# A change to a kernel

A Trainium2 kernel in raw Bass. Each change is traced through the code before it is run; then its result is given, and at the end why.

## The inputs

From the reference program:

~~~python
kernel_name = 'mk_cond_seq_d4_seqx_r4_2d3fc2'
~~~

The reference program's inputs, by name, type and shape:

~~~text
x: float32 [8, 512, 256]
cond_2048: float32 [8, 512]
itok_S_0_1023: int32 [512]
mask_BxS_ik0: int32 [8, 512]
mask_BxSx1_fk1: float32 [8, 512, 1]
L0_cond_norm_scale: float32 [256]
L0_cond_norm_bias: float32 [256]
L0_cond_Wq: float32 [256, 256]
L0_cond_bq: float32 [256]
L0_cond_Wk: float32 [256, 256]
L0_cond_bk: float32 [256]
L0_cond_Wv: float32 [256, 256]
L0_cond_bv: float32 [256]
L0_cond_film_emb_W: float32 [512, 512]
L0_cond_film_emb_b: float32 [512]
L0_cond_film_norm_scale: float32 [256]
L0_cond_film_norm_bias: float32 [256]
L0_cond_film_out_W: float32 [256, 256]
L0_cond_film_out_b: float32 [256]
L1_cond_ln_g: float32 [256]
L1_cond_ln_b: float32 [256]
L1_cond_ada_w: float32 [768, 512]
L1_cond_ada_b: float32 [768]
L1_cond_in_proj_w: float32 [1024, 256]
L1_cond_conv_w: float32 [512, 4]
L1_cond_conv_b: float32 [512]
L1_cond_x_proj_w: float32 [96, 512]
L1_cond_dt_proj_w: float32 [512, 64]
L1_cond_dt_proj_b: float32 [512]
L1_cond_A_log: float32 [512, 16]
L1_cond_D_param: float32 [512]
L1_cond_out_proj_w: float32 [256, 512]
L2_cond_W_ada: float32 [512, 768]
L2_cond_b_ada: float32 [768]
L2_cond_gamma: float32 [256]
L2_cond_beta: float32 [256]
L2_cond_W_in: float32 [256, 1024]
L2_cond_conv_w: float32 [512, 1, 4]
L2_cond_conv_b: float32 [512]
L2_cond_W_xp: float32 [512, 96]
L2_cond_W_dt: float32 [64, 512]
L2_cond_b_dt: float32 [512]
L2_cond_A_log: float32 [512, 16]
L2_cond_D_param: float32 [512]
L2_cond_W_out: float32 [512, 256]
L3_cond_ln_w: float32 [256]
L3_cond_ln_b: float32 [256]
L3_cond_Wq: float32 [256, 256]
L3_cond_bq: float32 [256]
L3_cond_Wk: float32 [256, 256]
L3_cond_bk: float32 [256]
L3_cond_Wv: float32 [256, 256]
L3_cond_bv: float32 [256]
L3_cond_W_emb: float32 [512, 512]
L3_cond_b_emb: float32 [512]
L3_cond_ln2_w: float32 [256]
L3_cond_ln2_b: float32 [256]
L3_cond_W_out: float32 [256, 256]
L3_cond_b_out: float32 [256]
~~~

## The kernel

This version passes the check below. Parts that the changes do not touch are left out, as marked.

~~~python
from contextlib import ExitStack
import concourse.bass as bass
from concourse import mybir
P = 128
B, T, D = 8, 512, 256
TT, DC = T // P, D // P
DI, CH, N = 512, 4, 16
DTR, TAPS = 64, 4
E = 512
EC = E // P
NB = 2 * N
EPS = 1e-5
MASKED = -1e30
HEADS = (16, 8)
ATT, SSM = (0, 3), (1, 2)
HALVES = 2
HC = CH // HALVES
# ... lines 18 to 38 left out
ATT_PACK = (("wq", DC * D), ("wk", DC * D), ("wv", DC * D), ("wo", DC * D),
            ("norm_g", DC), ("norm_b", DC), ("film_g", DC), ("film_b", DC), ("emb_b", 2 * DC), ("heads", P))
SSM_PACK = (("w_in", DC * 2 * DI), ("w_x", CH * (DTR + NB)), ("w_dt", DI), ("w_out", CH * D), ("conv_w", CH * TAPS),
            ("conv_b", CH), ("dt_b", CH), ("a_log", CH * N), ("d_skip", CH),
            ("norm_g", DC), ("norm_b", DC), ("ada_b", 3 * DC))
PIECES = 3
CONST_PACK = (("ident", P), ("token", TT), ("cond", EC * B), ("ones", P), ("pick", PIECES))
# ... lines 46 to 51 left out
MOD_AT = {0: 0, 3: 2 * DC + TT, 1: 4 * DC + 2 * TT, 2: 6 * DC + 2 * TT}
MODS = 8 * DC + 2 * TT
GATES_AT = 64
ATT_NAMES = ("lead", "norm", "root", "xn", "turn0", "xT0", "turn1", "xT1", "k0", "kmax0", "kexp0", "k1", "kmax1",
             "kexp1", "q0", "qsub0", "qexp0", "q1", "qsub1", "qexp1", "v0", "vkeep0", "v1", "vkeep1", "kT0", "knat0",
             "kT1", "knat1", "qT0", "qcopy0", "qT1", "qcopy1", "mix", "matt", "y0", "ys0", "y1", "ys1", "ynorm",
             "yroot", "yn", "yT0", "hid0", "act0", "yT1", "hid1", "act1", "out0", "res0", "out1", "res1", "done")
PREP_NAMES = ("norm", "root", "xn", "turn", "xT", "x01", "xc01", "cv01", "th01", "u01", "x23", "xc23", "cv23", "th23",
              "u23", "xp", "dtr", "dt01", "soft", "z01", "zt01", "z23", "zt23", "last")
POST_NAMES = ("lead", "spread", "gw", "out0", "out1", "res", "gather0", "gather1", "add")
# ... lines 62 to 65 left out
ATT_STAGES = by_name(ATT_NAMES, {
# ... lines 67 to 76 left out
    "D": (5, 0, 2, 3, 5, 6, 0, 0, 1, 0, 2, 4, 1, 2, 11, 2, 4, 1, 2, 2, 6, 5, 0, 4, 2, 4, 0, 1, 4, 3, 6, 4, 0, 0, 4, 1,
          5, 4, 3, 3, 4, 2, 1, 0, 3, 3, 1, 4, 0, 6, 0, 1),
    "last": (1, 1, 9, 0, 38, 0, 14, 2, 8, 3, 24, 30, 6, 4, 5, 13, 8, 10, 13, 12, 4, 12, 28, 0, 13, 26, 7, 23, 3, 2, 9,
# ... lines 80 to 106 left out
POST_FILLS = (("gate", "out0", "gather0"), ("out1", "gather1"))
ATT_FILLS = ("turn0", "turn1", "k0", "k1", "q0", "q1", "v0", "v1", "kT0", "kT1", "qT0", "qT1", "mix", "y0", "y1", "yT0",
             "yT1", "out0", "out1")
ATTENTIONS = 2 * B
LONE_ATTENTIONS = (0, ATTENTIONS - 1)
def att_bank_counts():
    before, table = [0, 0, 0], {}
    for ai in range(ATTENTIONS):
        for n, what in enumerate(ATT_FILLS):
            b = n % 3 if ai in LONE_ATTENTIONS else 0
            table[ai, what] = b, before[b]
# ... lines 118 to 120 left out
def fill_at(names, what, preps, tails, posts):
    bank = 0 if what in names[0] else 1
    before = len(PREP_FILLS[bank]) * preps + len(TAIL_FILLS[bank]) * tails + len(POST_FILLS[bank]) * posts
    return bank, before + names[bank].index(what)
# ... lines 125 to 152 left out
def prep_fill(pi, what):
    return fill_at(PREP_FILLS, what, pi, pi, max(pi - 1, 0))
def tail_fill(si, what):
    return fill_at(TAIL_FILLS, what, si + 1, si, max(si - 1, 0))
def post_fill(qi, what):
    started = min(qi + 2, SCANS)
    return fill_at(POST_FILLS, what, started, started, qi)
# ... lines 160 to 165 left out
def att_kind(ai):
    if ai < 2:
        return ("first", "second")[ai]
    return "last" if ai == ATTENTIONS - 1 else "C" if ai == ATTENTIONS - 2 else "ABCD"[(ai - 2) % 4]
def prep_kind(pi):
    return pi % SLOTS if pi else "first"
class Walk:
    def __init__(self, stages):
# ... lines 174 to 177 left out
        self.start["end"] = at
    def to(self, name):
        while self.now < self.start[name]:
            self.now += 1
            yield
    def over(self, ticks, count, steps):
        passed, n = 0, 0
        for n, _ in enumerate(steps, 1):
            while passed < min(ticks - 1, ticks * n // count):
                passed += 1
                self.now += 1
                yield
        assert n == count, (n, count)
class Chain:
    def __init__(self, work, ticks, start, end):
        self.work, self.ticks, self.start, self.end, self.done = work, ticks, start, end, 0
    def until(self, unit):
        due = self.ticks if unit >= self.end else int(self.ticks * (unit - self.start) / (self.end - self.start))
# ... lines 196 to 198 left out
        if unit >= self.end:
# ... lines 200 to 223 left out
    ai = 2
    for p in range(PAIRS):
        at = (1 + 4 * p) * UNITS
        for n, (layer, s) in enumerate(((0, 0), (0, 1), (3, 0), (3, 1))):
# ... lines 228 to 239 left out
def bass_cond_seq(nc, x, out, mask_cols, keep_cols, mask_rows0, mask_rows3, order, const_pack, att_packs, ssm_packs,
# ... lines 241 to 244 left out
    with ctx:
# ... lines 246 to 266 left out
        ident = cw("ident")
# ... lines 268 to 270 left out
        bias_rows = sb("bias_rows", [P, 3 * D], BF16)
        right_rows = sb("right_rows", [P, T], BF16)
        qv_bias = {layer: bias_rows[at, :] for layer, at in pieces.items()}
        ones_rows = {layer: right_rows[at, 0:P] for layer, at in pieces.items()}
        key_bias, mask_and_ones = (r[64:64 + 2 * PIECES, 0:T] for r in (bias_rows, right_rows))
        permute = sb("permute", [P, TT, T])
        neg_half = sb("neg_half", [P, TT])
        mod_all = sb("mod_all", [P, B, MODS])
        neg_a = {layer: sw(layer, "a_log") for layer in SSM}
        kept = sb("kept", [P, 6, CH, T])
        u, zh, dt, dtu = [kept[:, 0], kept[:, 1]], [kept[:, 2], kept[:, 3]], kept[:, 4], kept[:, 5]
        x_next = [sb(f"x_next{s}", [P, TT, D]) for s in range(2)]
        x_res = [sb(f"x_res{s}", [P, TT, D]) for s in range(2)]
        prep_xn = [u[s][:, 0:2].rearrange("p c (t d) -> p (c t) d", d=D) for s in range(2)]
        prep_xnT = [zh[s][:, 2:4] for s in range(2)]
        gated_w = [zh[s][:, 0:2].rearrange("p c (t d) -> p (c t) d", d=D) for s in range(2)]
        unsorted = [zh[s][:, 2:4] for s in range(2)]
        gate_nat = sw(SSM[0], "w_dt")[on_gates, :].rearrange("p (l d) -> p l d", d=D)
        skip_diag = {layer: sb(f"skip_diag{layer}", [P, CH, P]) for layer in SSM}
# ... lines 290 to 293 left out
        att_norm, prep_norm = ({k: sb(f"{n}_{k}", [P, TT, w]) for k, w in (
            ("stats", 6), ("mv", 3), ("var_eps", 1), ("minus", 1), ("rstd", 1), ("shift", 1))} for n in ("att", "prep"))
        xn = sb("xn", [P, TT, D])
        xnT = sb("xnT", [P, DC, T])
        kexp = sb("kexp", [P, DC, T])
        v = sb("v", [P, TT, D])
        kneg, ksum, krec = (sb(n, [P, DC]) for n in ("kneg", "ksum", "krec"))
        qstat = sb("qstat", [P, TT * 16])
        att = sb("att", [P, DC, P])
        q, y = xn, v
        knat = xnT[:].rearrange("p c (t d) -> p (c t) d", d=D)
# ... lines 305 to 308 left out
        order_i, order_f = x_res[0][:, 0:2, :].rearrange("p t d -> p (t d)").bitcast(I32), x_res[1][:, 0:2, :].rearrange("p t d -> p (t d)")
        mask_i, keep_f = x_res[0][:, 2, 0:B * TT].bitcast(I32), x_res[0][:, 3, 0:B * TT]
# ... lines 311 to 314 left out
        rows_f = decay[:, 2:4, :].rearrange("p k t -> p (k t)")[:, 0:3 * D]
        rest_f = c_rows[:, 0:2, :].rearrange("p k t -> p (k t)")[:, 0:3 * D]
        high_b, mid_b = (c_rows[:, 2:4, :].rearrange("p k t -> p (k t)")[:, n * T:n * T + 3 * D // 2].bitcast(BF16) for n in range(2))
        gate_bias = b_rows[0:B, 0, :].rearrange("p (l d) -> p l d", d=D)
        flat = kept[:].rearrange("p s c t -> p (s c t)")
        dt_at = 4 * CH * T
        film_sb = {0: u[1].rearrange("p c t -> p (c t)"), 3: zh[1].rearrange("p c t -> p (c t)")}
        ada_sb = {1: state[:].rearrange("p k t -> p (k t)")[:, 0:EC * 3 * D], 2: flat[:, dt_at:dt_at + EC * 3 * D]}
# ... lines 323 to 332 left out
        s_x, s_out = sems("x_loaded", 2), sems("x_out_stored", 2)
# ... lines 334 to 346 left out
        def past(eng, sem_, count):
            if count > 0:
                eng.wait_ge(sem_, count)
# ... lines 350 to 365 left out
        def filled(eng, place):
            b, count = place
            eng.wait_ge(pb_full[b], count + 1)
            return pb[b], pb_taken[b]
# ... lines 370 to 376 left out
        def tap_count(pi, c, n):
            return (pi * CH + c // 2 * 2) * (TAPS - 2) + n * 2 + c % 2
        def att_filled(eng, ai, what):
            b, before = ATT_FILL[ai, what]
            eng.wait_ge(pa_full[b], before + 1)
            return att_banks[b], pa_taken[b]
        def att_bank(ai, what):
            b, _ = ATT_FILL[ai, what]
            return att_banks[b], pa_taken[b]
        def att_taken(eng, ai, *fills):
            for what in fills:
                b, before = ATT_FILL[ai, what]
                eng.wait_ge(pa_taken[b], before + 1)
        def before_attention(eng, ai):
            if ai > 0:
                att_taken(eng, ai - 1, "out0", "out1")
# ... lines 393 to 396 left out
        def halves(tile, h):
            return tile[:, 2 * h:2 * h + 2, :]
        def by_token(b):
            return b[:].rearrange("p (t d) -> p t d", d=D)
        block = ctx.enter_context(nc.Block())
        @block.sync
        def _(sp):
# ... lines 404 to 406 left out
            sp.dma_start(x_next[0][:], rows_by_tile(x[0])).then_inc(s_x[0], 16)
# ... lines 408 to 414 left out
            sp.dma_start(x_next[1][:], rows_by_tile(x[1])).then_inc(s_x[1], 16)
# ... lines 416 to 419 left out
            def used(si, g):
                first = si * UNITS + HC * g
                for k in range(first, first + HC):
                    if kind_of(k) == BESIDE:
                        past(sp, m_inject[BESIDE], nth(k))
                    if kind_of(k) == SPREAD:
                        past(sp, m_brow, nth(k))
            def feed(si, parity):
                for g in range(HALVES * N + 1):
# ... lines 429 to 435 left out
                    if g > 0:
                        slot, n = (g - 1) % ROWS, (g - 1) % N
                        past(sp, m_prod, si * UNITS + HC * (g - ROWS))
# ... lines 439 to 441 left out
            for s in range(2):
                sp.wait_ge(s_out[s], 16 * PAIRS)
        @block.gpsimd
        def _(pool):
# ... lines 446 to 450 left out
            def setup():
                yield from Walk(SETUP_STAGES).to("end")
# ... lines 453 to 458 left out
            def attention(ai, layer, s, b):
# ... lines 460 to 465 left out
                yield from w.to("end")
            def step_sizes(si, s, h):
# ... lines 468 to 470 left out
                past(pool, m_scan, si * UNITS - (HALVES - 1 - h) * HALF_UNITS)
                pool.tensor_tensor(dtu[:, c], dt[:, c], u[s][:, c], ALU.mult).then_inc(p_dtu, 1)
            def before(pi, layer, s, b):
# ... lines 474 to 479 left out
                yield from w.to("end")
            def tail(si, layer, s):
# ... lines 482 to 484 left out
                yield from w.to("end")
            def after(qi, layer, s, b):
                yield from Walk(POST_STAGES[qi % SLOTS]).to("end")
# ... lines 488 to 503 left out
            def fold(half, n, source, into):
                pool.wait_ge(m_prod, half * HALF_UNITS + (into + 1) * QUAD)
                pool.dma_start(quad_states(half, into), quad_states(half, source),
                               accum_op=ALU.add).then_inc(m_fold[n], 16)
# ... lines 508 to 520 left out
        def _(act):
            act.dma_start(att_sb[0][:], att_packs[0]).then_inc(s_att_w[0], 16)
            act.wait_ge(s_zero, 1)
            for n, layer in enumerate(ATT):
                for r in range(3):
                    act.dma_start(rows_f[pieces[layer], r * D:(r + 1) * D],
                                  att_rows[layer][r].partition_broadcast(PIECES)).then_inc(s_rows[layer], 16)
                act.dma_start(rows_f[key_pieces, n * D:(n + 1) * D],
# ... lines 529 to 536 left out
            def setup():
                w = Walk(SETUP_STAGES)
                for stage, layer in (("neg", 1), ("c3", 2)):
# ... lines 540 to 542 left out
                    for c in range(CH):
                        ins = act.activation(skip_diag[layer][:, c, :], ident, ACT.Copy, scale=sw(layer, "d_skip")[:, c:c + 1])
                    ins.then_inc(s_skip, 1)
                yield from w.to("end")
            def normed(norm, src, dst, root, k, done):
                act.wait_ge(root, k)
                for t in range(TT):
                    ins = act.activation(dst[:, t, :], src[:, t, :], ACT.Identity, scale=norm["rstd"][:, t, 0:1],
                                         bias=norm["shift"][:, t, 0:1])
                    if t == TT - 1:
                        ins.then_inc(done, 1)
                    yield
            def attention(ai, layer, s, b):
                stages = ATT_STAGES[att_kind(ai)]
                w = Walk(stages)
                src = x_next[s] if layer == 0 else x_res[s]
                at = ATT.index(layer)
                before_attention(act, ai)
                if layer == 0 and b >= 2:
                    for h in range(2):
                        taken(act, post_fill(2 * (b - s) - 4 + s, f"out{h}"))
                    act.dma_start(x_next[s][:], rows_by_tile(x[b])).then_inc(s_x[s], 16)
# ... lines 565 to 570 left out
                yield from w.over(stages["xn"], TT, normed(att_norm, src, xn, a_rstd, 2 * ai + 1, a_xn))
                for c in range(DC):
# ... lines 573 to 575 left out
                    pa, done = att_filled(act, ai, f"turn{c}")
                    act.activation(xnT[:, c, :], pa[:], ACT.Identity, scale=aw(layer, "norm_g")[:, c:c + 1],
                                   bias=aw(layer, "norm_b")[:, c:c + 1]).then_inc(done, 1)
                for c in range(DC):
# ... lines 580 to 582 left out
                    act.activation(kexp[:, c, :], pa[:], ACT.Exp, bias=kneg[:, c:c + 1],
                                   accum_out=ksum[:, c:c + 1]).then_inc(done, 1)
                yield from w.to("q0")
                for c in range(DC):
                    act.wait_ge(a_krec, ai + 1)
                    act.activation(kexp[:, c, :], kexp[:, c, :], ACT.Copy, scale=krec[:, c:c + 1]).then_inc(a_kn, 1)
                for h in range(2):
# ... lines 590 to 592 left out
                    act.activation(halves(q, h), by_token(pa), ACT.Exp).then_inc(done, 1)
                keep = mod_cols(b, MOD_AT[layer] + 2 * DC, TT)
                scale, shift = mod_cols(b, MOD_AT[layer], DC), mod_cols(b, MOD_AT[layer] + DC, DC)
                if b == 0:
                    act.wait_ge(s_mod[layer], 1)
                for h in range(2):
                    yield from w.to(f"vkeep{h}")
                    pa, done = att_filled(act, ai, f"v{h}")
                    for t in range(2 * h, 2 * h + 2):
                        ins = act.activation(v[:, t, :], pa[:, (t % 2) * D:(t % 2 + 1) * D], ACT.Copy,
                                             scale=keep[:, t:t + 1])
                    ins.then_inc(done, 1)
                for h in range(2):
                    yield from w.to(f"knat{h}")
                    pa, done = att_filled(act, ai, f"kT{h}")
                    act.activation(xnT[:, h, :], pa[:], ACT.Copy).then_inc(done, 1)
                for c in range(DC):
                    yield from w.to(f"qcopy{c}")
                    pa, done = att_filled(act, ai, f"qT{c}")
                    act.activation(qT[:, c, :], pa[:], ACT.Copy).then_inc(done, 1)
                yield from w.to("yn")
                yield from w.over(stages["yn"], TT, normed(att_norm, y, xn, a_rstd, 2 * ai + 2, a_xn))
                for c in range(DC):
                    yield from w.to(f"hid{c}")
# ... lines 617 to 622 stand in the diff
                    act.dma_start(rows_by_tile(out[b]), x_res[s][:]).then_inc(s_out[s], 16)
                yield from w.to("end")
            def soft(si, layer, h):
                for k, place in enumerate(dt_fills(si, h)):
                    at = h * HC + k
                    src, done = filled(act, place)
                    act.activation(dt[:, at, :], src[:], ACT.Softplus,
                                   bias=sw(layer, "dt_b")[:, at:at + 1]).then_inc(done, 1)
            def before(pi, layer, s, b):
                stages = PREP_STAGES[prep_kind(pi)]
                w = Walk(stages)
                src = x_next[s] if layer == 1 else x_res[s]
                yield from w.to("xn")
                yield from w.over(stages["xn"], TT, normed(prep_norm, src, prep_xn[s], p_rstd, pi + 1, p_xn))
                yield from w.to("xT")
                scale, shift = mod_cols(b, MOD_AT[layer], DC), mod_cols(b, MOD_AT[layer] + DC, DC)
                if b == 0:
                    act.wait_ge(s_mod[layer], 1)
                for c in range(DC):
                    bank_, done = filled(act, prep_fill(pi, f"turn{c}"))
                    act.activation(prep_xnT[s][:, c, :], bank_[:], ACT.Identity, scale=scale[:, c:c + 1],
                                   bias=shift[:, c:c + 1]).then_inc(done, 1)
                for first in (0, 2):
                    yield from w.to("xc01" if first == 0 else "xc23")
                    for c in range(first, first + 2):
                        bank_, _ = filled(act, prep_fill(pi, f"x{c}"))
                        act.activation(u[s][:, c, :], bank_[:], ACT.Identity, scale=tap(layer, c, TAPS - 1),
                                       bias=sw(layer, "conv_b")[:, c:c + 1]).then_inc(p_last_tap, 1)
# ... lines 651 to 655 left out
                past(act, p_flat, 16 * pi)
                bank_, done = filled(act, prep_fill(pi, "xp"))
                act.activation(x_dbl[:], bank_[0:DTR + NB, :], ACT.Copy).then_inc(done, 1)
                taken(act, prep_fill(pi, "xp"))
                past(act, m_prod, (pi - 1) * UNITS)
                act.dma_start(flat_rows[PARITY[layer, s]], x_dbl[DTR:DTR + NB, :]).then_inc(p_flat, 16)
                yield from w.to("soft")
                soft(pi, layer, 0)
                def silu_z(c):
                    bank_, done = filled(act, prep_fill(pi, f"z{c}"))
                    if c == 2:
                        act.wait_ge(pb_full[1], prep_fill(pi, "z3")[1] + 1)
                    act.activation(zh[s][:, c, :], bank_[:], ACT.Silu).then_inc(done, 1)
                yield from w.to("zt01")
                silu_z(0)
                silu_z(1)
                yield from w.to("zt23")
                silu_z(2)
                silu_z(3)
                yield from w.to("end")
            def tail(si, layer, s):
                w = Walk(TAIL_STAGES[si % SLOTS])
                yield from w.to("soft")
                soft(si, layer, 1)
                yield from w.to("end")
# ... lines 681 to 691 stand in the diff
                if n == 0:
                    taken(act, dt_fills(si, half)[c2])
                if g < BANKS:
                    act.wait_ge(s_neg_a, 2)
                    act.wait_ge(s_gate_nat, 2)
                past(act, m_scan, g - BANKS + 1)
                act.activation(mix_banks[g % BANKS][:], dt[:, c, :], ACT.Exp,
                               scale=neg_a[scan_of(si)[0]][:, c * N + n:c * N + n + 1]).then_inc(m_decay[BESIDE], 1)
            def b_row_in_bank(g):
                si, half, n, c2, c = split(g)
                row = half * N + n
                act.wait_ge(b_loaded[row % ROWS], 16 * (si * (HALVES * N // ROWS) + row // ROWS + 1))
                past(act, m_scan, g - BANKS + 1)
                act.activation(mix_banks[g % BANKS][:], b_rows[:, row % ROWS], ACT.Copy).then_inc(m_brow, 1)
            def decay_beside(g):
                si, half, n, c2, c = split(g)
                if n == 0:
                    taken(act, dt_fills(si, half)[c2])
                if nth(g) > DECAYS:
                    act.wait_ge(m_scan, spread_unit(nth(g) - DECAYS) + 1)
                act.activation(decay[:, nth(g) % DECAYS, :], dt[:, c, :], ACT.Exp,
# ... lines 713 to 722 left out
        def _(dve):
# ... lines 724 to 735 left out
            setup_link(dve.tensor_scalar(masks_f[:, 1], masks_f[:, 1], -1.0, 1.0, ALU.mult, ALU.add))
# ... lines 737 to 740 left out
            keep0, keep3 = (mod_all[:, :, MOD_AT[n] + 2 * DC:MOD_AT[n] + 2 * DC + TT] for n in ATT)
            setup_link(dve.tensor_scalar(keep0, mask_i.rearrange("p (b t) -> p b t", t=TT), 1.0, None, ALU.is_equal))
            setup_link(dve.tensor_scalar(keep0, keep0, -1.0, 1.0, ALU.mult, ALU.add))
            setup_link(dve.tensor_copy(keep3, keep_f.rearrange("p (b t) -> p b t", t=TT)))
            def bias_pieces():
# ... lines 746 to 750 left out
                for rows_ in (slice(0, 64), key_pieces):
                    setup_link(dve.tensor_scalar(bias_rows[rows_, :], high_b[rows_, :], cw("pick")[rows_, 0:1], None, ALU.mult))
                    for n, piece in ((1, mid_b), (2, rest_f)):
                        setup_link(dve.scalar_tensor_tensor(bias_rows[rows_, :], piece[rows_, :], cw("pick")[rows_, n:n + 1],
                                                            bias_rows[rows_, :], ALU.mult, ALU.add))
                dve.sem_inc(s_bias, 1)
            def modulation(layer):
                dve.wait_ge(s_cond_pe[layer], 1)
                is_att = layer in ATT
                bias = aw(layer, "emb_b") if is_att else sw(layer, "ada_b")[:, 0:2 * DC]
# ... lines 761 to 763 left out
                setup_link(dve.tensor_tensor(mod_raw[:], cond_banks[layer][:, 0:2 * DC * B].rearrange("p (m b) -> p m b", b=B),
                                             bias.unsqueeze(2).broadcast_to([P, 2 * DC, B]), ALU.add))
                at_scale, at_shift = (0, DC) if is_att else (DC, 0)
                for c in range(DC):
# ... lines 768 to 770 left out
                    setup_link(dve.tensor_scalar(to_s, sc, 1.0, g[:, c:c + 1], ALU.add, ALU.mult))
                    setup_link(dve.tensor_scalar(to_h, sc, 1.0, b[:, c:c + 1], ALU.add, ALU.mult))
                    setup_link(dve.tensor_tensor(to_h, to_h, sh, ALU.add))
                dve.sem_inc(s_mod[layer], 1)
            def setup():
                w = Walk(SETUP_STAGES)
                for layer in range(4):
                    yield from w.to(f"m{layer}")
                    modulation(layer)
                    if layer == 1:
# ... lines 781 to 783 left out
                        for t in range(TT):
                            ins = dve.tensor_scalar(permute[:, t, :], order_f, cw("token")[:, t:t + 1], None, ALU.is_equal)
# ... lines 786 to 791 left out
                for n, layer in enumerate(SSM):
                    dve.wait_ge(s_gate_pe, n + 1)
                    dve.tensor_tensor(gate_nat[:, n, :], gate_banks[n][0:B, 0:D], gate_bias[:, n, :],
                                      ALU.add).then_inc(s_gate_nat, 1)
                yield from w.to("end")
            def moments(norm, src, var, link):
                stats, mv = norm["stats"], norm["mv"]
                for t in range(TT):
                    ins = dve.bn_stats(stats[:, t, :], src[:, t, :])
                link(ins)
                for t in range(TT):
                    ins = dve.bn_aggr(mv[:, t, 0:2], stats[:, t, :])
                link(ins)
                dve.tensor_reduce(norm["var_eps"][:, :, 0], mv[:, :, 1:3], AX, ALU.add)
# ... lines 806 to 813 left out
            def attention(ai, layer, s, b):
# ... lines 815 to 817 left out
                width = D // heads
                link, count = chain(a_links, ai, ATT_LINKS)
                src = x_next[s] if layer == 0 else x_res[s]
# ... lines 821 to 823 left out
                past(dve, a_rstd, 2 * ai)
                if ai == 0:
                    dve.wait_ge(s_eps, 2)
                moments(att_norm, src, a_var, link)
                if ai == 0:
                    bias_pieces()
                for c in range(DC):
                    yield from w.to(f"kmax{c}")
                    pa, _ = att_filled(dve, ai, f"k{c}")
                    dve.tensor_reduce(kneg[:, c:c + 1], pa[:], AX, ALU.max, negate=True).then_inc(a_kmax, 1)
                yield from w.to("q0")
                att_taken(dve, ai, "k0", "k1")
                dve.reciprocal(krec[:], ksum[:]).then_inc(a_krec, 1)
                def grouped(pa):
                    return pa[:].rearrange("p (g w) -> p g w", w=width)
                qs = [qstat[:, h * 2 * heads:(h + 1) * 2 * heads] for h in range(2)]
                for h in range(2):
                    yield from w.to(f"qsub{h}")
                    pa, _ = att_filled(dve, ai, f"q{h}")
                    link(dve.tensor_reduce(qs[h], grouped(pa), AX, ALU.max))
                    dve.tensor_tensor(grouped(pa), grouped(pa), qs[h].unsqueeze(2).broadcast_to([P, 2 * heads, width]),
                                      ALU.subtract).then_inc(a_qsub, 1)
                yield from w.to("matt")
                pa, done = att_filled(dve, ai, "mix")
                link(dve.reciprocal(qstat[:, 0:TT * heads], pa[:, DC * P:DC * P + TT * heads]))
                dve.tensor_tensor(att[:], pa[:, 0:DC * P].rearrange("p (c n) -> p c n", c=DC),
                                  aw(layer, "heads").unsqueeze(1).broadcast_to([P, DC, P]), ALU.mult).then_inc(done, 1)
                for h in range(2):
                    yield from w.to(f"ys{h}")
                    pa, done = att_filled(dve, ai, f"y{h}")
                    dve.tensor_tensor(halves(y, h).rearrange("p t (g w) -> p (t g) w", w=width), grouped(pa),
                                      qs[h].unsqueeze(2).broadcast_to([P, 2 * heads, width]), ALU.mult).then_inc(done, 1)
# ... lines 856 to 865 stand in the diff
            def before(pi, layer, s, b):
                stages = PREP_STAGES[prep_kind(pi)]
                w = Walk(stages)
                link, count = chain(p_links, pi, PREP_LINKS)
                src = x_next[s] if layer == 1 else x_res[s]
                past(dve, p_rstd, pi)
                moments(prep_norm, src, p_var, link)
                for first in (0, 2):
                    yield from w.to("cv01" if first == 0 else "cv23")
                    for n in range(TAPS - 1):
                        k = TAPS - 2 - n
                        late = TAPS - 1 - k
                        for c in range(first, first + 2):
                            b_, _ = prep_fill(pi, f"x{c}")
                            if n == 0:
                                dve.wait_ge(p_last_tap, pi * CH + c + 1)
                            else:
                                dve.wait_ge(p_taps, tap_count(pi, c, n - 1) + 1)
                            dve.scalar_tensor_tensor(u[s][:, c, late:], pb[b_][:, 0:T - late], tap(layer, c, k),
                                                     u[s][:, c, late:], ALU.mult, ALU.add).then_inc(
                                                         pb_taken[b_] if k == 0 else p_taps, 1)
                yield from w.to("end")
                assert count[0] == PREP_LINKS, count
            def tail(si, layer, s):
                yield from Walk(TAIL_STAGES[si % SLOTS]).to("end")
            def after(qi, layer, s, b):
                stages = POST_STAGES[qi % SLOTS]
                w = Walk(stages)
                w_out = sw(layer, "w_out").rearrange("p (c n) -> p c n", c=CH)
                yield from w.to("gw")
# ... lines 896 to 914 stand in the diff
            def inject(g):
                si, half, n, c2, c = split(g)
                if n == 0:
                    dve.wait_ge(p_dtu, si * HALVES + half + 1)
                dve.wait_ge(m_brow, nth(g))
                row = mix_banks[g % BANKS]
                dve.tensor_tensor(row[:], dtu[:, c, :], row[:], ALU.mult).then_inc(m_inject[SPREAD], 1)
            def scan(g):
                st, mixed = state[:, g % STATES], mix_banks[g % BANKS][:]
                dve.wait_ge(m_decay[kind_of(g)], nth(g))
                dve.wait_ge(m_inject[kind_of(g)], nth(g))
                if kind_of(g) == BESIDE:
                    ins = dve.tensor_tensor_scan(st, mixed, st, 0.0, ALU.mult, ALU.add)
                else:
                    state_free(dve, g - STATES)
                    ins = dve.tensor_tensor_scan(st, decay[:, nth(g) % DECAYS], mixed, 0.0, ALU.mult, ALU.add)
                ins.then_inc(m_scan, 1)
            def gate(si, half, c2):
                layer, s = scan_of(si)
                c = half * HC + c2
                if c == 0:
                    taken(dve, prep_fill(si, "z2"))
                    taken(dve, prep_fill(si, "z3"))
                dve.wait_ge(m_sum, SUM_COUNT[BANK_SUMS[si * HALVES + half, c2][-1]])
# ... lines 939 to 952 left out
        def _(pe):
            pe.wait_ge(s_const, 16)
            def setup():
                w = Walk(SETUP_STAGES)
                def products(layer):
                    weights = film_sb[layer] if layer in ATT else ada_sb[layer]
                    for c in range(2 * DC):
                        for k in range(EC):
                            ins = pe.matmul(cond_banks[layer][:, c * B:(c + 1) * B], weights[:, k, c * P:(c + 1) * P],
# ... lines 962 to 965 left out
                def gates():
                    for n, layer in enumerate(SSM):
                        for k in range(EC):
                            ins = pe.matmul(gate_banks[n][0:B, 0:D], silu_c[:, k, :], ada_sb[layer][:, k, 2 * D:3 * D],
                                            start=(k == 0), stop=(k == EC - 1))
                            if k == EC - 1:
                                ins.then_inc(s_gate_pe, 1)
                            yield
                pe.wait_ge(s_silu, 1)
                for layer in range(4):
                    yield from w.to(f"c{layer}")
                    pe.wait_ge(s_cond_w[layer], 16)
                    if layer == 3:
                        pe.wait_ge(s_mod[0], 1)
                    yield from w.over(SETUP_STAGES[f"c{layer}"], 2 * DC * EC, products(layer))
                yield from w.to("gates")
                pe.wait_ge(s_mod[1], 1)
                pe.wait_ge(s_mod[2], 1)
                yield from w.over(SETUP_STAGES["gates"], 2 * EC, gates())
                yield from w.to("end")
            def attention(ai, layer, s, b):
                stages = ATT_STAGES[att_kind(ai)]
# ... lines 988 to 993 stand in the diff
                    past(pe, pa_taken[b_], before)
                    return att_banks[b_], pa_full[b_]
                def turn(what, src, c):
                    pa, done = free(what)
                    for t in range(TT):
                        ins = pe.transpose(pa[:, t * P:(t + 1) * P], src[:, t, c * P:(c + 1) * P], ident)
                    ins.then_inc(done, 1)
                def keys(e):
                    pa, done = free(f"k{e}")
                    for c in range(DC):
                        pe.matmul(pa[:], wt["wk"][:, c, e * P:(e + 1) * P], xnT[:, c, :], start=(c == 0), stop=False)
                        yield
# ... lines 1006 to 1017 stand in the diff
                            if t % 2 and c == DC - 1:
                                ins.then_inc(done, 1)
                            yield
                pe_steps = 2 * DC
                for c in range(DC):
                    yield from w.to(f"turn{c}")
                    pe.wait_ge(a_xn, 2 * ai + 1)
                    turn(f"turn{c}", xn, c)
                for e in range(DC):
                    yield from w.to(f"k{e}")
                    if e == 0:
                        pe.wait_ge(s_bias, 1)
                        pe.wait_ge(a_mask, 16 * ai + 16)
                        att_taken(pe, ai, "turn0", "turn1")
                    yield from w.over(stages[f"k{e}"], DC + 1, keys(e))
                for what, weights, bias in (("q", wt["wq"], qv_bias[layer][:, 0:D]), ("v", wt["wv"], qv_bias[layer][:, D:2 * D])):
                    for h in range(2):
                        yield from w.to(f"{what}{h}")
                        yield from w.over(stages[f"{what}{h}"], pe_steps, per_token(what, h, xnT, weights, bias))
                for h in range(2):
# ... lines 1038 to 1040 left out
                    for t in range(2 * h, 2 * h + 2):
                        for c in range(DC):
                            ins = pe.transpose(of(pa, t, c), kexp[:, c, t * P:(t + 1) * P], ident)
# ... lines 1044 to 1051 left out
                over, across = (v, knat) if layer == 0 else (knat, v)
                for c in range(DC):
                    for t in range(TT):
                        ins = pe.matmul(pa[:, c * P:(c + 1) * P], over[:, t, c * P:(c + 1) * P],
                                        across[:, t, c * P:(c + 1) * P], start=(t == 0), stop=(t == TT - 1))
                att_taken(pe, ai, "qT0", "qT1")
                per_chunk = HEADS[at] // DC
                for t in range(TT):
                    for c in range(DC):
                        first = DC * P + (t * DC + c) * per_chunk
                        ins = pe.matmul(pa[:, first:first + per_chunk], qT[:, c, t * P:(t + 1) * P],
                                        aw(layer, "heads")[:, ::P // per_chunk], start=True, stop=True)
                ins.then_inc(done, 1)
                for h in range(2):
                    yield from w.to(f"y{h}")
                    att_taken(pe, ai, "mix")
                    pa, done = free(f"y{h}")
                    for t in range(2 * h, 2 * h + 2):
                        for c in range(DC):
                            ins = pe.matmul(of(pa, t, c), qT[:, c, t * P:(t + 1) * P], att[:, c, :], start=True, stop=True)
                    ins.then_inc(done, 1)
                for c in range(DC):
                    yield from w.to(f"yT{c}")
                    pe.wait_ge(a_xn, 2 * ai + 2)
                    turn(f"yT{c}", xn, c)
# ... lines 1077 to 1083 stand in the diff
                past(pe, pb_taken[b_], count)
                return pb[b_], pb_full[b_]
            def steps(si, layer, c, place):
                dst, done = free(place)
                w_dt = sw(layer, "w_dt")[0:DTR, :]
                pe.matmul(dst[:], w_dt[:, c * P:(c + 1) * P], x_dbl[0:DTR, :], start=True, stop=True).then_inc(done, 1)
            def before(pi, layer, s, b):
                stages = PREP_STAGES[prep_kind(pi)]
                w = Walk(stages)
                w_in = sw(layer, "w_in").rearrange("p (c n) -> p c n", c=DC)
                w_x = sw(layer, "w_x").rearrange("p (c n) -> p c n", c=CH)
                xn_, xnT_ = prep_xn[s], prep_xnT[s]
                def turn():
                    for c in range(DC):
                        dst, done = free(prep_fill(pi, f"turn{c}"))
                        for t in range(TT):
                            if layer == 1:
                                ins = pe.transpose(dst[:, t * P:(t + 1) * P], xn_[:, t, c * P:(c + 1) * P], ident)
                            else:
                                ins = pe.matmul(dst[:], xn_[:, t, c * P:(c + 1) * P], permute[:, t, :],
                                                start=(t == 0), stop=(t == TT - 1))
                            if t == TT - 1:
                                ins.then_inc(done, 1)
                            yield
                def expand(what, first, at):
                    for e in range(first, first + 2):
                        dst, done = free(prep_fill(pi, f"{what}{e}"))
                        for c in range(DC):
                            ins = pe.matmul(dst[:], w_in[:, c, (at + e) * P:(at + e + 1) * P], xnT_[:, c, :],
# ... lines 1113 to 1116 left out
                def steps_b_c():
                    dst, done = free(prep_fill(pi, "xp"))
                    taken(pe, prep_fill(pi, "x3"))
                    pe.wait_ge(p_u, pi * CH + CH)
                    for c in range(CH):
                        ins = pe.matmul(dst[0:DTR + NB, :], w_x[:, c, :], u[s][:, c, :], start=(c == 0), stop=(c == CH - 1))
                        if c == CH - 1:
# ... lines 1124 to 1132 left out
                yield from w.over(stages["turn"], DC * TT, turn())
                yield from w.to("x01")
                taken(pe, prep_fill(pi, "turn1"))
                yield from w.over(stages["x01"], 2 * DC, expand("x", 0, 0))
                yield from w.to("x23")
                yield from w.over(stages["x23"], 2 * DC, expand("x", 2, 0))
                yield from w.to("xp")
                yield from w.over(stages["xp"], CH, steps_b_c())
                yield from w.to("dt01")
                taken(pe, prep_fill(pi, "xp"))
                steps(pi, layer, 1, prep_fill(pi, "dt1"))
                steps(pi, layer, 0, prep_fill(pi, "dt0"))
                yield from w.to("z01")
                yield from w.over(stages["z01"], 2 * DC, expand("z", 0, CH))
                yield from w.to("z23")
                yield from w.over(stages["z23"], 2 * DC, expand("z", 2, CH))
                yield from w.to("end")
            def tail(si, layer, s):
                w = Walk(TAIL_STAGES[si % SLOTS])
                steps(si, layer, 2, tail_fill(si, "dt2"))
                steps(si, layer, 3, tail_fill(si, "dt3"))
                yield from w.to("end")
            def after(qi, layer, s, b):
# ... lines 1156 to 1167 stand in the diff
                yield from w.to("spread")
                dst, done = free(post_fill(qi, "gate"))
                pe.matmul(dst[:, 0:D], ident[on_gates, GATES_AT + b:GATES_AT + b + 1].broadcast_to([B, P]),
                          gate_nat[:, layer - 1, :], start=True, stop=True).then_inc(done, 1)
# ... lines 1172 to 1180 stand in the diff
                    for h in range(2):
# ... lines 1182 to 1189 stand in the diff
                c = half * HC + c2
                if c < HC:
                    pe.wait_ge(s_gate_nat, 2)
                    pe.wait_ge(s_mod[3], 1)
                    pe.wait_ge(s_skip, 2)
                past(pe, m_gate, si * CH + c - HC + 1)
                pe.wait_ge(p_u, si * CH + c + 1)
                pe.matmul(y_banks[c2][:], skip_diag[layer][:, c, :], u[s][:, c, :], start=True, stop=False)
            def sum_up(g):
                si, half, n, c2, c = split(g)
                in_bank = BANK_SUMS[g // HALF_UNITS, c2]
                if g == in_bank[0]:
                    skip(si, half, c2)
                pe.wait_ge(m_prod, g + 1)
                for n in fold_into(g):
                    pe.wait_ge(m_fold[n], 16 * (g // HALF_UNITS) + 16)
                pe.matmul(y_banks[c2][:], ident, state[:, g % STATES], start=False, stop=(g == in_bank[-1])).then_inc(m_sum, 1)
            def unit(g, part):
                for j in SUMS_AT.get(g, ())[part::2]:
                    sum_up(j)
            run_batches(setup, attention, before, tail, after, unit)
ATT_LINKS, PREP_LINKS = 7, 2
PARITY = {(layer, s): s for layer in SSM for s in range(2)}
def kernel(**inputs):
# ... lines 1214 to 1235 left out
    def heads(n):
        w = np.arange(P) // (D // n)
        return (w[:, None] == w[None, :]).astype(np.float32)
    att_packs, ssm_packs, film_w, ada_w, att_rows = {}, {}, {}, {}, {}
    for n, (layer, names) in enumerate((
# ... lines 1241 to 1245 left out
        parts = dict(wq=chunks(g("Wq")), wk=chunks(g("Wk")), wv=chunks(g("Wv")), wo=chunks(ow),
# ... lines 1247 to 1252 left out
    for layer in SSM:
# ... lines 1254 to 1265 left out
        gate_rows.append(give(f"gate_row_{layer}", ab[2 * D:]))
    mask = a["mask_BxSx1_fk1"].reshape(B, T)
    by_tile = lambda m: m.reshape(B, TT, P).transpose(2, 0, 1).reshape(P, B * TT)
    parts = dict(ident=np.eye(P, dtype=np.float32), token=np.arange(T, dtype=np.float32).reshape(TT, P).T,
# ... lines 1270 to 1278 left out
    out = nc.dram_tensor("out", (B, T, D), mb.dt.float32, kind="ExternalOutput").ap()
# ... lines 1280 to 1283 left out
~~~

## The check

Each version is built for the chip and then run in the instruction-level simulator with its race detector on. The run must end, and the outputs must be finite and agree with the reference within bounds. A version can fail by a data race, a semaphore race, a deadlock, NaN or inf, wrong values, a read of memory that it has not written, or a refusal by the build. The simulator fills memory that was never written with NaN and refuses most reads of bytes that still belong to an earlier tile. The race detector takes semaphore waits and drains, with what follows from them, as order. Queue order serves between TensorE's matmuls and transposes, except in the row-tile case below; on another engine it does not order a compute instruction's write after an earlier compute instruction's read, whatever the distance. It also counts as data races, when nothing orders them, two engines on one PSUM bank and 32-partition quadrant, reads included; two matmuls from different row tiles of one tiling mode into one bank and quadrant; and two Pool instructions in which different Q7 cores both read or both write the same 16 partitions, the cores being counted from each operand's start partition. A wait on an engine's compute instruction covers its earlier compute instructions. Most reads of SBUF or PSUM bytes last written under another tensor's name are refused, padding included.

## Change 1, to the kernel above

~~~diff
--- before.py
+++ after.py
@@ -617,6 +617,10 @@
                     pa, done = att_filled(act, ai, f"yT{c}")
                     act.activation(xnT[:, c, :], pa[:], ACT.Silu, scale=scale[:, c:c + 1],
                                    bias=shift[:, c:c + 1]).then_inc(done, 1)
+                for h in range(2):
+                    yield from w.to(f"res{h}")
+                    pa, done = att_filled(act, ai, f"out{h}")
+                    act.activation(halves(src, h), by_token(pa), ACT.Copy).then_inc(done, 1)
                 yield from w.to("done")
                 if layer == 3:
                     att_taken(act, ai, "out0", "out1")
@@ -681,11 +685,20 @@
             def after(qi, layer, s, b):
                 stages = POST_STAGES[qi % SLOTS]
                 w = Walk(stages)
+                yield from w.to("res")
+                if layer == 1:
+                    past(act, s_out[s], 8 * (b - s))
+                for h in range(2):
+                    bank_, done = filled(act, post_fill(qi, f"out{h}"))
+                    if layer == 1:
+                        act.activation(halves(x_res[s], h), by_token(bank_), ACT.Copy).then_inc(done, 2)
+                    else:
+                        act.activation(unsorted[s][:, h, :], bank_[:], ACT.Copy).then_inc(done, 1)
                 if layer == 2:
-                    yield from w.to("res")
+                    yield from w.to("add")
                     for h in range(2):
-                        bank_, done = filled(act, post_fill(qi, f"out{h}"))
-                        act.activation(unsorted[s][:, h, :], bank_[:], ACT.Copy).then_inc(done, 1)
+                        bank_, done = filled(act, post_fill(qi, f"gather{h}"))
+                        act.activation(halves(x_res[s], h), by_token(bank_), ACT.Copy).then_inc(done, 1)
                 yield from w.to("end")
             def decay_in_bank(g):
                 si, half, n, c2, c = split(g)
@@ -856,10 +869,6 @@
                 yield from w.to("ynorm")
                 att_taken(dve, ai, "y0", "y1")
                 moments(att_norm, y, a_var, link)
-                for h in range(2):
-                    yield from w.to(f"res{h}")
-                    pa, done = att_filled(dve, ai, f"out{h}")
-                    dve.tensor_tensor(halves(src, h), by_token(pa), halves(src, h), ALU.add).then_inc(done, 1)
                 att_taken(dve, ai, "out0", "out1")
                 yield from w.to("end")
                 assert count[0] == ATT_LINKS, count
@@ -896,19 +905,8 @@
                 bank_, done = filled(dve, post_fill(qi, "gate"))
                 dve.tensor_tensor(gated_w[s], w_out, bank_[:, 0:D].unsqueeze(1).broadcast_to([P, CH, D]),
                                   ALU.mult).then_inc(done, 1)
-                if layer == 1:
-                    yield from w.to("res")
-                    past(dve, s_out[s], 8 * (b - s))
-                    for h in range(2):
-                        bank_, done = filled(dve, post_fill(qi, f"out{h}"))
-                        dve.tensor_tensor(halves(x_res[s], h), by_token(bank_), halves(x_next[s], h), ALU.add).then_inc(done, 2)
-                    last = "out"
-                else:
-                    yield from w.to("add")
-                    for h in range(2):
-                        bank_, done = filled(dve, post_fill(qi, f"gather{h}"))
-                        dve.tensor_tensor(halves(x_res[s], h), by_token(bank_), halves(x_res[s], h), ALU.add).then_inc(done, 1)
-                    last = "gather"
+                yield from w.to("res" if layer == 1 else "add")
+                last = "out" if layer == 1 else "gather"
                 for h in range(2):
                     taken(dve, post_fill(qi, f"{last}{h}"))
                 yield from w.to("end")
@@ -988,6 +986,7 @@
                 w = Walk(stages)
                 wt = {n: aw(layer, n).rearrange("p (c n) -> p c n", c=DC) for n in ("wq", "wk", "wv", "wo")}
                 at = ATT.index(layer)
+                src = x_next[s] if layer == 0 else x_res[s]
                 of = lambda pa, h, c: pa[:, (h % 2) * D + c * P:(h % 2) * D + (c + 1) * P]
                 def free(what):
                     b_, before = ATT_FILL[ai, what]
@@ -1006,12 +1005,15 @@
                     pe.matmul(pa[:], key_bias[:, at * D + e * P:at * D + (e + 1) * P], mask_and_ones, start=False,
                               stop=True).then_inc(done, 1)
                     yield
-                def per_token(what, h, lhs, weights, bias=None):
+                def per_token(what, h, lhs, weights, bias=None, res=None):
                     pa, done = free(f"{what}{h}")
                     for t in range(2 * h, 2 * h + 2):
                         dst = pa[:, (t % 2) * D:(t % 2 + 1) * D]
                         if bias is not None:
                             pe.matmul(dst, ones_rows[layer], bias, start=True, stop=False)
+                        if res is not None:
+                            pe.matmul(dst, ident, res[:, t, :], start=False, stop=False)
+                            yield
                         for c in range(DC):
                             ins = pe.matmul(dst, lhs[:, c, t * P:(t + 1) * P], weights[:, c, :],
                                             start=(c == 0 and bias is None), stop=(c == DC - 1))
@@ -1077,7 +1079,8 @@
                 for h in range(2):
                     yield from w.to(f"out{h}")
                     att_taken(pe, ai, "yT0", "yT1")
-                    yield from w.over(stages[f"out{h}"], pe_steps, per_token("out", h, xnT, wt["wo"], qv_bias[layer][:, 2 * D:]))
+                    yield from w.over(stages[f"out{h}"], pe_steps + 2,
+                                      per_token("out", h, xnT, wt["wo"], qv_bias[layer][:, 2 * D:], src))
                 yield from w.to("end")
             def free(place):
                 b_, count = place
@@ -1156,12 +1159,15 @@
                 stages = POST_STAGES[qi % SLOTS]
                 w = Walk(stages)
                 fills = 2 if layer == 1 else 1
-                def per_token(what, h, lhs, weights, inc):
+                def per_token(what, h, lhs, weights, inc, res=None):
                     dst, done = free(post_fill(qi, f"{what}{h}"))
                     for t in range(2 * h, 2 * h + 2):
+                        if res is not None:
+                            pe.matmul(dst[:, (t % 2) * D:(t % 2 + 1) * D], ident, res[:, t, :], start=True, stop=False)
+                            yield
                         for c in range(CH):
                             ins = pe.matmul(dst[:, (t % 2) * D:(t % 2 + 1) * D], lhs[:, c, t * P:(t + 1) * P],
-                                            weights[:, c, :], start=(c == 0), stop=(c == CH - 1))
+                                            weights[:, c, :], start=(c == 0 and res is None), stop=(c == CH - 1))
                             if t % 2 and c == CH - 1:
                                 ins.then_inc(done, inc)
                             yield
@@ -1172,9 +1178,10 @@
                 yield from w.to("out0")
                 pe.wait_ge(m_gate, qi * CH + CH)
                 taken(pe, post_fill(qi, "gate"))
-                yield from w.over(stages["out0"], 2 * CH, per_token("out", 0, u[s], gated_w[s], fills))
+                before_out, steps = (x_next[s], 2 * CH + 2) if layer == 1 else (None, 2 * CH)
+                yield from w.over(stages["out0"], steps, per_token("out", 0, u[s], gated_w[s], fills, before_out))
                 yield from w.to("out1")
-                yield from w.over(stages["out1"], 2 * CH, per_token("out", 1, u[s], gated_w[s], fills))
+                yield from w.over(stages["out1"], steps, per_token("out", 1, u[s], gated_w[s], fills, before_out))
                 if layer == 2:
                     spread = unsorted[s].rearrange("p c (t d) -> p (c t) d", d=D)
                     yield from w.to("gather0")
@@ -1182,8 +1189,8 @@
                         taken(pe, post_fill(qi, f"out{h}"))
                     for h in range(2):
                         yield from w.to(f"gather{h}")
-                        yield from w.over(stages[f"gather{h}"], 2 * TT,
-                                          per_token("gather", h, permute, spread, 1))
+                        yield from w.over(stages[f"gather{h}"], 2 * TT + 2,
+                                          per_token("gather", h, permute, spread, 1, x_res[s]))
                 yield from w.to("end")
             def skip(si, half, c2):
                 layer, s = scan_of(si)
~~~

### Trace

1. The hunks in order.
 - ACT attention: two new `Copy` activations per attention, bank of `out{h}` to `halves(src, h)`, incrementing `pa_taken`.
 - ACT `after`: copies `out{h}` (layer 1 into `x_res[s]`, increment 2; layer 2 into `unsorted[s]`), then the gathers into `x_res[s]`. The `s_out` wait comes along.
 - DVE attention: the loop with two `w.to(f"res{h}")` yields, two `att_filled` waits and two adds goes; `att_taken(dve, ai, "out0", "out1")` stays.
 - DVE `after`: the adds go; a `w.to` and the `taken` waits stay.
 - PE attention: `src`, a `res` argument, an identity matmul per token tile, count `pe_steps + 2`.
 - PE `after`: the same with `x_next[s]` or `x_res[s]`, counts 10.

2. Do the generator counts match the `assert n == count`? Attention `out`: two values of t, each yielding once for `res` and `DC` = 2 times, so 6; `pe_steps + 2` = 4 + 2 = 6. `after` in layer 1: 2 × (1 + 4) = 10 = `2 * CH + 2`; layer 2 passes None and gets 8. Gather: 2 × (1 + 4) = 10 = `2 * TT + 2`. The local `steps` in `after` hides the function `steps` only there, where it is not called. The counts agree.

3. Do the accumulation flags hold? In attention the bias matmul has `start=True` on 256 columns, then identity with `start=False`, then two weight matmuls, the last with `stop`. The second t starts in the other 256 columns and clears the bank's bits, but the first group is finished by then and its data stays; the Trainium skill's PSUM page says `first_mm` clears bits, not data. In `after`, identity has `start=True` and the weights take `start=(c == 0 and res is None)` = False. One output is 256 fp32, inside a bank. The sum is bias + residual + product once, and the ACT copy adds nothing again. Values are right.

4. Does PE read the residual after it was written? For attention, PE reaches `out` after `a_xn` and `att_taken(pe, ai, "yT0", "yT1")`; ACT's `normed` already read the same `src` behind `a_rstd`, which follows DVE's moments of `src`. For `after` in layer 1, PE waits `m_gate`, a DVE increment; DVE had earlier passed the end-of-attention wait on ACT's writes of `x_next[s]` before its moments in `before`. For the gather, `x_res[s]` was written in layer 1 and has since been through attention-independent preparation of layer 2, where DVE and ACT read it behind DVE's `taken` waits. The written bytes carry the same names throughout.

5. Are the ACT overwrites ordered after readers? ACT writes `halves(src, 0)` after `pa_full` of out0, whose increment sits on the last matmul of that half, after the identity reads. The reload of `x_next[s]` waits on `post_fill(2 * (b - s) - 4 + s, ...)`: for b=2, s=0 that is 0, for b=4, s=0 it is 4, the layer-1 scan of the previous pair, taken by ACT after PE's read. At b=0 `x_res` also held setup data (`order_f`, `mask_i`) read by DVE; ACT's write follows PE's `out`, hence `m_gate`, which covers earlier DVE instructions. No race appears here.

6. Layer 1 fills: PE increments by `fills` = 2 and ACT by 2, as DVE did; the totals are unchanged. ACT reads PSUM and writes SBUF, which is legal.

7. The removed DVE block took its yields with it. What remains is, in sequence, `yield from w.to("ynorm")`, `att_taken(dve, ai, "y0", "y1")`, `moments(att_norm, y, a_var, link)`, `att_taken(dve, ai, "out0", "out1")`, `yield from w.to("end")`. `moments` is called without `yield from`, so it is no stage boundary. Is the wait for out0 and out1 therefore issued at tick `ynorm`? Yes: DVE's stream blocks there until ACT has copied out1. Before, the wait stood behind `w.to("res1")`.

8. How far away is out1? In kind "D" the durations from `ynorm` are 3, yroot 3, yn 4, yT0 2, hid0 1, act0 0, yT1 3, hid1 3, act1 1, out0 4, res0 0, out1 6, then res1. That is 30 ticks. The printed row totals about 150 ticks, and four attentions share a pair's span starting at `(1 + 4 * p) * UNITS`. If each gets about UNITS = 64 units, 30 ticks are about a dozen scan units. DVE's scans of those units are emitted after its blocked wait.

9. Can ACT reach `hid` and `res` without those scans? ACT's stream interleaves the attention with per-unit work. Both `decay_in_bank(g)` and `b_row_in_bank(g)` begin with `past(act, m_scan, g - BANKS + 1)`, on the few `mix_banks`. `m_scan` is incremented only in DVE's `scan(g)`. Say DVE blocks with scans below g0 issued. PSUM has 8 banks; `pb` takes two and `y_banks` two, and the attention at least one, so `mix_banks` can be at most three. ACT at unit g0 + 4 then needs `m_scan` of at least g0 + 2, above the g0 that can arrive. ACT stops there, ahead of the `res1` copy roughly a dozen units on.

10. PE offers a second closure. `sum_up(g)` waits `pe.wait_ge(m_prod, g + 1)`, and the products come after scans. PE issues sums from `SUMS_AT` between `yT0` and `out1`, so it too stops short of out1. The table's lag is left out, but the ACT cycle alone suffices: DVE waits for ACT's `pa_taken`, ACT waits for `m_scan`, and `m_scan` waits for DVE.

11. Could the first attentions escape? Attention 0 runs without scans beside it, and after `moments` it needs only ACT, PE and Pool, so it may pass. From `ai = 2`, attentions run beside scan units, and the cycle of step 9 is met on every schedule since it follows from program order.

12. DVE's `after` keeps `w.to("res")` or `w.to("add")` before its waits, so the same question there closes: the waits stand at the stage where ACT copies.

13. Weighing: no race, wrong value or illegal operand was found. Moving DVE's wait to `ynorm` makes a cycle through the scan banks, independent of timing. The chunking of ticks into units is partly left out, which leaves a small doubt. The forecast is that the simulator stops with the engines waiting on each other.

Verdict before the run: it deadlocks (chance of passing: 6 in 100).

### Result

The version deadlocked.

~~~text
DeadlockException: Deadlock detected!
simulate(): machine quiescent with 18 timeline(s) still parked — deadlock:
  Core 0: ACT waits for DVE, DVE waits for ACT.
  Core 0: ACT is stuck at I-7228 (Activation, kernel.py:718): m_scanned (Sem175) is 10 and must be >= 11. DVE I-12949 (TensorScalarPtr, kernel.py:925) would add 1, but comes 3 instructions after I-12945, where DVE is stuck; 1013 more instructions would add to it.
  Core 0: DVE is stuck at I-12945 (EventSemaphore, just before kernel.py:919): att_bank_taken0 (Sem153) is 22 and must be >= 25. ACT I-7261 (Activation, kernel.py:618) would add 1, but comes 21 instructions after I-7228, where ACT is stuck; 257 more instructions would add to 
~~~

## Trying a fix

Steps 7 and 9 name this cycle, but it closes at attention 1, not from `ai = 2`: DVE needs `att_bank_taken0` 25 (out0, 7 + 17 + 1) at 22, while ACT's `b_row_in_bank` activation needs `m_scanned` 11 at 10. The wait belongs behind stage `done`, after both copies.

~~~diff
--- before.py
+++ after.py
@@ -870,4 +870,5 @@
                 att_taken(dve, ai, "y0", "y1")
                 moments(att_norm, y, a_var, link)
+                yield from w.to("done")
                 att_taken(dve, ai, "out0", "out1")
                 yield from w.to("end")
~~~

The restored yields let DVE's scans be issued between `ynorm` and `done`, so ACT's bank waits can pass before DVE waits for the copies. The wait still orders them before DVE's next use of `src`. The total of ticks is unchanged. The left-out lead of ACT over the scans could still close a shorter cycle here or at `res` and `add` in `after`, and the deadlock may have hidden a race. Passing is more likely than not. Chance of passing: 77 in 100.

The patched version passed the check.

The run confirms that moving DVE's wait to `done` breaks the cycle and that the deadlock hid no further failure of the check; the patched version was not run on a chip. The patch cures the fault. It keeps the whole change and adds no wait. The shorter cycle that the forecast feared at `res` and `add` in `after` rested on left-out scheduling and did not appear, so no other place needs mending.

## Why change 1 failed

A wait blocks everything later on its engine's queue. The rule comes from the code and the message. Before the change, the two `yield from w.to(f"res{h}")` protected these lines: DVE's scans were issued between `moments` and its wait on the out banks. A chip would hang too: the Trainium skill's page "Debugging Trainium Hangs" names unsatisfiable semaphore waits as a cause of hangs, and its page "PSUM — Partial Sum Buffer" calls the VectorE and ScalarE queues strict FIFO.

The trace in hindsight. The trace's forecast was right. Steps 7 and 9 decided it: the lost yields with the wait at `ynorm`, and ACT held by `m_scan`.

Step 11 is false in "From `ai = 2`, attentions run beside scan units": attention 1 already met scans, and the deadlock closed there. Step 8 is false in "about 150 ticks": the printed "D" row sums to 137; its 30 ticks from `ynorm` to the end of `out1` are right. Step 9 is false in "begin with": in both functions other waits stand before the one on `m_scan`, which does not change the cycle.

Step 8's "about a dozen scan units" rested on left-out scheduling; the deadlock shows that the distance was long enough, not how long it was. Step 10's PE closure rested on the left-out `SUMS_AT`, and the message names only ACT and DVE. Step 12's conclusion is borne out: the patched version leaves the waits in DVE's `after` at `res` and `add`, and it passed.

To carry over. When work moves to another engine, check at which stage each remaining wait of the old engine is now issued, because yields may have left with the removed block. Then check whether the new engine, directly or through another engine, needs anything queued behind that wait in order to meet it.
